# Three-product half-convolution extended to the second pass, with a smaller spilled set and a new second-pass block, bank and semaphore plan

A Trainium2 kernel in raw Bass, reviewed for correctness before it was run.

## The reference

~~~python
import numpy as np
import jax
import jax.numpy as jnp
def _softmax(x, axis=-1):
    return jax.nn.softmax(x, axis=axis)
def _gelu(x):
    return jax.nn.gelu(x, approximate=True)
def _silu(x):
    return jax.nn.silu(x)
def _sigmoid(x):
    return jax.nn.sigmoid(x)
def _layernorm(x, axis=-1, eps=1e-5):
    m = jnp.mean(x, axis=axis, keepdims=True)
    v = jnp.var(x, axis=axis, keepdims=True)
    return (x - m) / jnp.sqrt(v + eps)
def _scatter_add(tgt, idx, src, axis=0):
    return tgt.at[idx].add(src)
def _segment_sum(src, seg, n):
    return jax.ops.segment_sum(src, seg, n)
kernel_name = 'mk_conv_preact_d1_conv_nchw512_05ad7e'
def setup_inputs(seed: int = 0):
    np.random.seed(seed)
    _w = jnp.asarray
    def _rec_inputs():
        import jax
        import jax.numpy as jnp
        _gk = jax.random.key(seed)
        x = -8.268e-05 + 0.9999 * jax.random.normal(jax.random.fold_in(_gk, 1), (32, 512, 56, 56), jnp.float32)
        return x
    x = _rec_inputs()
    def _L0_conv_setup():
        import jax, jax.numpy as jnp
        import numpy as np
        IN_C = 512
        OUT_C = 512
        S = 1
        EPS = 1e-05
        key = jax.random.key(seed)
        k1, k2 = jax.random.split(key)
        x = jax.random.normal(k1, (32, IN_C, 56, 56), dtype=jnp.float32)
        conv = jax.random.normal(k2, (IN_C + (OUT_C - 1) * S, 1, 1), dtype=jnp.float32)
        gamma = jnp.ones((OUT_C,), dtype=jnp.float32)
        beta = jnp.zeros((OUT_C,), dtype=jnp.float32)
        return {'x': x, 'conv': conv, 'gamma': gamma, 'beta': beta}
    _L0_conv_all = _L0_conv_setup()
    _L0_conv_in = {k: v for k, v in _L0_conv_all.items() if k in ('conv', 'gamma', 'beta', )}
    del _L0_conv_all
    return {
        "x": x,
        "L0_conv_conv": _L0_conv_in["conv"],
        "L0_conv_gamma": _L0_conv_in["gamma"],
        "L0_conv_beta": _L0_conv_in["beta"],
    }
def reference(x, L0_conv_conv, L0_conv_gamma, L0_conv_beta):
    import jax
    import jax.numpy as jnp
    def _L0_conv_ref(x, conv, gamma, beta):
        import jax, jax.numpy as jnp
        import numpy as np
        IN_C = 512
        OUT_C = 512
        S = 1
        EPS = 1e-05
        idx = jnp.arange(IN_C)[None, :] + S * jnp.arange(OUT_C)[:, None]
        kernel = conv[:, 0, 0][idx]
        out = jnp.einsum('bchw,oc->bohw', x, kernel)
        mean = jnp.mean(out, axis=(0, 2, 3), keepdims=True)
        var = jnp.var(out, axis=(0, 2, 3), keepdims=True)
        out = (out - mean) * jax.lax.rsqrt(var + EPS)
        out = out * gamma[None, :, None, None] + beta[None, :, None, None]
        return jax.nn.relu(out)
    def _gn(v, G=32, eps=1e-5):
        B_, C_, H_, W_ = v.shape
        g = v.reshape(B_, G, C_ // G, H_, W_)
        m = jnp.mean(g, axis=(2, 3, 4), keepdims=True)
        s = jnp.var(g, axis=(2, 3, 4), keepdims=True)
        return ((g - m) / jnp.sqrt(s + eps)).reshape(v.shape)
    def _ln_c(v, eps=1e-6):
        m = jnp.mean(v, axis=1, keepdims=True)
        s = jnp.var(v, axis=1, keepdims=True)
        return (v - m) / jnp.sqrt(s + eps)
    def _ln_t(v, eps=1e-5):
        m = jnp.mean(v, axis=-1, keepdims=True)
        s = jnp.var(v, axis=-1, keepdims=True)
        return (v - m) / jnp.sqrt(s + eps)
    def _to_tokens(v):
        B_, C_, H_, W_ = v.shape
        return v.reshape(B_, C_, H_ * W_).transpose(0, 2, 1)
    def _from_tokens(t, like):
        B_, C_, H_, W_ = like.shape
        return t.transpose(0, 2, 1).reshape(B_, C_, H_, W_)
    x = x + _L0_conv_ref(_gn(x), L0_conv_conv, L0_conv_gamma, L0_conv_beta)
    return x
_drawn_inputs = setup_inputs
def setup_inputs(seed=0):
    import zlib
    import numpy as np
    out = dict(_drawn_inputs(seed))
    spreads = {'L0_conv_gamma': (1.0, 0.2), 'L0_conv_beta': (0.0, 0.1)}
    factors = {}
    for name, (base, spread) in spreads.items():
        noise = np.random.default_rng([zlib.crc32(name.encode()), seed]).standard_normal(out[name].shape)
        drawn = base * np.exp(spread * noise) if base else spread * noise
        out[name] = jnp.asarray(drawn.astype(out[name].dtype))
    for name, factor in factors.items():
        out[name] = (out[name] * factor).astype(out[name].dtype)
    return out
~~~

## The kernel before

This version passed the check below.

~~~python
from contextlib import ExitStack
import numpy as np
import concourse.bass as bass
from concourse import mybir
F32 = mybir.dt.float32
F16 = mybir.dt.float16
ALU = mybir.AluOpType
ACT = mybir.ActivationFunctionType
AX_X = mybir.AxisListType.X
P = 128
GROUPS = 32
GN_EPS = 1e-5
BN_EPS = 1e-5
G_SCALE = 64.0
W_MAX = 1024.0
SPILLED = (2, 4, 6, 9, 11, 13)
THREE = (0, 2, 3, 4, 6, 7, 9, 10, 11, 13)
STORE_LAG = 4
def conv_block_kernel(nc, x, conv, gamma, beta, group_avg, out):
    B, C, S = x.shape
    CT = C // P
    NCH = 7
    N = S // NCH
    PAIRS = B // 2
    U = 2 * NCH
    WCOLS = (2 * CT - 1) * P
    DCOLS = (CT - 1) * P
    NBANK = 7
    TAPS = conv.shape[0]
    NSP = len(SPILLED)
    FORMED = [l for l in range(U) if l not in SPILLED]
    NF = len(FORMED)
    assert NF % 2 == 0 and FORMED[:2] == [0, 1]
    NT = len(THREE)
    CH = CT // 2
    YS = 3
    YT = NSP // YS
    SPLITS = 3
    assert NSP % YS == 0 and NT % 2 == 0 and set(SPILLED) <= set(THREE)
    BLOCKS = []
    for l in range(U):
        if l in THREE:
            BLOCKS += [(l, "both", 0), (l, "both", 1), (l, "low", 0), (l, "high", 0), (l, "low", 1), (l, "high", 1)]
        else:
            BLOCKS += [(l, "whole", ot) for ot in range(CT)]
    NB = len(BLOCKS)
    FIRST = [min(b for b in range(NB) if BLOCKS[b][0] == l) for l in range(U)] + [NB]
    SUMS = [(0, "low", 0), (2, "high", 0), (1, "low", 1), (3, "high", 1)]
    RESULTS = []
    for l in range(U):
        if l in SPILLED:
            RESULTS.append((l, 0))
        else:
            r = FORMED.index(l) - 2
            RESULTS.append((FORMED[r], 0) if r >= 0 else (FORMED[r + NF], -1))
    PLACE = {l: q + (U if offset else 0) for q, (l, offset) in enumerate(RESULTS)}
    RELEASE = [PLACE[FORMED[r - 2]] + 1 - 2 - (U if r < 2 else 0) for r in range(NF)]
    pairs = "(j h) (t p) s -> j h p t s"
    x_v = x.rearrange(pairs, h=2, p=P)
    out_v = out.rearrange(pairs, h=2, p=P)
    y_scratch = nc.dram_tensor("y_scratch", (PAIRS, NSP, P, CT * N), F32, kind="Internal").ap()
    y_v = y_scratch.rearrange("j i p (t s) -> j i p t s", t=CT)
    hankel_src = bass.AP(conv.tensor, 0, [[1, P], [1, WCOLS]])
    conv_rows = bass.AP(conv.tensor, 0, [[0, P], [1, TAPS]])
    with ExitStack() as ctx:
        def sb(name, shape, dt=F32):
            return ctx.enter_context(nc.sbuf_tensor(name, shape, dt))
        def sem(name):
            return ctx.enter_context(nc.semaphore(name))
        xbuf = sb("xbuf", [P, 2, CT, S])
        split = sb("split", [P, SPLITS, 2, CT + CH, N], F16)
        y_sb = sb("y_sb", [P, YS, CT, N])
        work = sb("work", [P, 4 * CT * N])
        hankel = work[:, 0:WCOLS]
        diffs = work[:, WCOLS:WCOLS + 2 * DCOLS].rearrange("p (a u) -> p a u", a=2)
        taps = work[:, WCOLS + 2 * DCOLS:WCOLS + 2 * DCOLS + TAPS]
        chunks = work[:, :].rearrange("p (i t n) -> p i t n", i=4, t=CT)
        y_tmp = chunks[:, 0]
        both_sb = chunks[:, 1].rearrange("p (a t) n -> p a t n", a=2)
        x_sum = chunks[:, 2].rearrange("p (a t) n -> p a t n", a=2)
        g2 = chunks[:, 0:2]
        r2 = chunks[:, 2:4]
        w_hi = sb("w_hi", [P, WCOLS], F16)
        w_lo = sb("w_lo", [P, WCOLS], F16)
        d_hi = sb("d_hi", [P, 2, DCOLS], F16)
        d_lo = sb("d_lo", [P, 2, DCOLS], F16)
        gavg = sb("gavg", [P, P])
        gam = sb("gam", [P, CT])
        bet = sb("bet", [P, CT])
        w_scale = sb("w_scale", [P, 4])
        x_stats = sb("x_stats", [P, 2, CT, NCH, 6])
        x_mv = sb("x_mv", [P, CT, 2])
        g_mean = sb("g_mean", [P, CT])
        dev = sb("dev", [P, CT])
        dev2 = sb("dev2", [P, CT])
        g_e = sb("g_e", [P, CT])
        g_var = sb("g_var", [P, CT])
        g_std = sb("g_std", [P, CT])
        g_r = sb("g_r", [P, CT])
        g_t = sb("g_t", [P, CT])
        coef = sb("coef", [P, 2, 2, CT])
        coef_all = sb("coef_all", [P, B, 2, CT])
        y_stats = sb("y_stats", [P, CT, NCH, 6])
        y_mv = sb("y_mv", [P, CT, B, 2])
        y_mv1 = sb("y_mv1", [P, CT, 2])
        fence = sb("fence", [P, 1])
        m_stats = sb("m_stats", [P, CT, 6])
        m_mv = sb("m_mv", [P, CT, 2])
        v_sum = sb("v_sum", [P, CT])
        b_var = sb("b_var", [P, CT])
        b_std = sb("b_std", [P, CT])
        b_r = sb("b_r", [P, CT])
        b_t = sb("b_t", [P, CT])
        bn_a = sb("bn_a", [P, CT])
        bn_b = sb("bn_b", [P, CT])
        banks = [ctx.enter_context(nc.psum_tensor(f"y_ps{i}", [P, 512], F32)) for i in range(NBANK)]
        stat_ps = ctx.enter_context(nc.psum_tensor("stat_ps", [P, 512], F32))
        banks2 = banks + [stat_ps]
        conv_in = sem("conv_in")
        const_in = sem("const_in")
        x_in = [[sem(f"x_in_{h}_{k}") for k in range(NCH)] for h in range(2)]
        w_ready = sem("w_ready")
        mv_ready = sem("mv_ready")
        gm_ready = sem("gm_ready")
        ge_ready = sem("ge_ready")
        gv_ready = sem("gv_ready")
        var_ready = sem("var_ready")
        std_ready = sem("std_ready")
        coef_ready = sem("coef_ready")
        g_ready = sem("g_ready")
        hi_ready = sem("hi_ready")
        lo_ready = sem("lo_ready")
        lo1_ready = sem("lo1_ready")
        x_sum_ready = sem("x_sum_ready")
        sum_hi_ready = sem("sum_hi_ready")
        sum_lo_ready = sem("sum_lo_ready")
        y_done = sem("y_done")
        both_moved = sem("both_moved")
        y_summed = sem("y_summed")
        y_counted = sem("y_counted")
        y_out = [sem(f"y_out_{i}") for i in range(YS)]
        dve_link = sem("dve_link")
        bvar_ready = sem("bvar_ready")
        bstd_ready = sem("bstd_ready")
        bn_ready = sem("bn_ready")
        y_back = [sem(f"y_back_{i}") for i in range(YS)]
        coef2_ready = sem("coef2_ready")
        g2_ready = sem("g2_ready")
        hi2_ready = sem("hi2_ready")
        lo2_ready = sem("lo2_ready")
        y2_done = sem("y2_done")
        relu_ready = sem("relu_ready")
        spill_link = sem("spill_link")
        sum_ready = sem("sum_ready")
        out_done = [sem(f"out_done_{i}") for i in range(U)]
        block = ctx.enter_context(nc.Block())
        def cols(k):
            return slice(k * N, (k + 1) * N)
        @block.sync
        def _(sp):
            sp.dma_start(taps, conv_rows).then_inc(conv_in, 16)
            sp.dma_start(hankel, hankel_src).then_inc(conv_in, 16)
            sp.dma_start(gavg[:, :], group_avg).then_inc(const_in, 16)
            with nc.allow_non_contiguous_dma(reason="two vectors of 512 values"):
                sp.dma_start(gam[:, :], gamma.rearrange("(t p) -> p t", p=P)).then_inc(const_in, 16)
                sp.dma_start(bet[:, :], beta.rearrange("(t p) -> p t", p=P)).then_inc(const_in, 16)
            def at(view, i, base):
                return view[base] if type(i) is int else view[base:][i]
            def chunk(view, i, base, l):
                return at(view, i, base)[l // NCH][:, :, cols(l % NCH)]
            def load_x(i, base, l):
                h, k = l // NCH, l % NCH
                sp.dma_start(xbuf[:, h, :, cols(k)], chunk(x_v, i, base, l)).then_inc(x_in[h][k], 16)
            def store_y(i, base, l):
                spill = SPILLED.index(l)
                slot = spill % YS
                sp.wait_ge(y_summed, CT * (NT * (i + base) + THREE.index(l) + 1))
                sp.dma_start(at(y_v, i, base)[spill], y_sb[:, slot]).then_inc(y_out[slot], 16)
            for l in range(U):
                load_x(0, 0, l)
            def pair(i, base, first=False, last=False):
                for l in range(U):
                    lagged = (l - 2) % U
                    if lagged in SPILLED and not (first and l < 2):
                        store_y(i, base + (l - 2) // U, lagged)
                    sp.wait_ge(lo_ready, U * (i + base) + l + 1)
                    sp.wait_ge(lo1_ready, U * (i + base) + l + 1)
                    load_x(i, 0 if last else base + 1, l)
            pair(0, 0, first=True)
            with sp.Fori(0, PAIRS - 2) as i:
                pair(i, 1)
            pair(0, PAIRS - 1, last=True)
            for l in range(U - 2, U):
                if l in SPILLED:
                    store_y(0, PAIRS - 1, l)
            def load_y(i, base, spill):
                sp.dma_start(y_sb[:, spill % YS], at(y_v, i, base)[spill]).then_inc(y_back[spill % YS], 16)
            for slot in range(YS):
                sp.wait_ge(y_out[slot], 16 * YT * PAIRS)
                sp.wait_ge(y_counted, CT * (U * (PAIRS - 1) + SPILLED[NSP - YS + slot] + 1))
                load_y(0, 0, slot)
            def store_out(i, base, q):
                l, offset = RESULTS[q]
                sp.wait_ge(sum_ready, U * (i + base) - 2 + q + 1)
                sp.dma_start(chunk(out_v, i, base + offset, l),
                             xbuf[:, l // NCH, :, cols(l % NCH)]).then_inc(out_done[l], 16)
            def reload_x(i, base, l):
                sp.wait_ge(out_done[l], 16 * (i + base))
                load_x(i, base, l)
            def pair2(i, base, first=False, last=False):
                for q in range(U):
                    if first and q < 2:
                        continue
                    store_out(i, base, q)
                    if RESULTS[q][0] in SPILLED:
                        spill = SPILLED.index(RESULTS[q][0]) + YS
                        if spill < NSP:
                            load_y(i, base, spill)
                        elif not last:
                            load_y(i, base + 1, spill - NSP)
                    if q >= STORE_LAG and not (first and q < STORE_LAG + 2):
                        l, offset = RESULTS[q - STORE_LAG]
                        if not (last and offset == 0):
                            reload_x(i, base + offset + 1, l)
                    if q < STORE_LAG and not first:
                        l, offset = RESULTS[q - STORE_LAG + U]
                        reload_x(i, base + offset, l)
            pair2(0, 0, first=True)
            with sp.Fori(0, PAIRS - 2) as i:
                pair2(i, 1)
            pair2(0, PAIRS - 1, last=True)
            for q in range(2):
                store_out(0, PAIRS, q)
            for l in range(U):
                sp.wait_ge(out_done[l], 16 * PAIRS)
        @block.vector
        def _(dve):
            v = nc.vector
            links = [0, 0]
            def link(ins):
                links[1] += 1
                ins.then_inc(dve_link, 1)
                dve.wait_ge(dve_link, links[0] + links[1])
            def count_x(j, l):
                h, k = l // NCH, l % NCH
                dve.wait_ge(x_in[h][k], 16 * (j + 1))
                for ct in range(CT):
                    last = v.bn_stats(x_stats[:, h, ct, k, :], xbuf[:, h, ct, cols(k)])
                return last
            def pass_wait(source):
                v.tensor_copy(fence[:, :], source)
            def channel_moments(h):
                pass_wait(x_stats[:, h, 0, NCH - 1, 0:1])
                for ct in range(CT):
                    last = v.bn_aggr(x_mv[:, ct, :], x_stats[:, h, ct, :, :].rearrange("p k s -> p (k s)"))
                last.then_inc(mv_ready, 1)
            def second_moments(image):
                dve.wait_ge(gm_ready, image + 1)
                link(v.tensor_copy(g_mean[:, :], stat_ps[:, 0:CT]))
                link(v.tensor_tensor(dev[:, :], x_mv[:, :, 0], g_mean[:, :], ALU.subtract))
                link(v.tensor_tensor(dev2[:, :], dev[:, :], dev[:, :], ALU.mult))
                v.tensor_tensor(g_e[:, :], x_mv[:, :, 1], dev2[:, :], ALU.add).then_inc(ge_ready, 1)
            def variance(image):
                dve.wait_ge(gv_ready, image + 1)
                v.tensor_scalar(g_var[:, :], stat_ps[:, CT:2 * CT], GN_EPS, None, ALU.add).then_inc(var_ready, 1)
            def newton(r, t, var, std):
                link(v.reciprocal(r, std))
                link(v.tensor_tensor(t, r, r, ALU.mult))
                link(v.tensor_tensor(t, t, var, ALU.mult))
                link(v.tensor_scalar(t, t, -0.5, 1.5, ALU.mult, ALU.add))
            def coefficients(image, h):
                dve.wait_ge(std_ready, image + 1)
                newton(g_r[:, :], g_t[:, :], g_var[:, :], g_std[:, :])
                link(v.scalar_tensor_tensor(coef[:, h, 0, :], g_r[:, :], G_SCALE, g_t[:, :], ALU.mult, ALU.mult))
                link(v.scalar_tensor_tensor(coef[:, h, 1, :], g_mean[:, :], -1.0, coef[:, h, 0, :],
                                            ALU.mult, ALU.mult))
                v.tensor_copy(coef_all[:, image], coef[:, h]).then_inc(coef_ready, 1)
            def make_lo(h, k, place, n):
                dve.wait_ge(hi_ready, n + 1)
                v.tensor_tensor(split[:, place, 1, 0:CH], xbuf[:, h, 0:CH, cols(k)], split[:, place, 0, 0:CH],
                                ALU.subtract).then_inc(lo_ready, 1)
            def sum_y(j, l, first):
                t = THREE.index(l)
                y = y_sb[:, SPILLED.index(l) % YS] if l in SPILLED else y_tmp
                if l in SPILLED and not (first and SPILLED.index(l) < YS):
                    spill = SPILLED.index(l)
                    dve.wait_ge(y_out[spill % YS], 16 * (YT * j + spill // YS))
                for ot, kind, row in SUMS:
                    dve.wait_ge(both_moved, CH * (NT * j + t) + row + 1)
                    block = BLOCKS.index((l, kind, row))
                    dve.wait_ge(y_done, NB * j + block + 1)
                    v.tensor_tensor(y[:, ot, :], banks[block % NBANK][:, 0:N], both_sb[:, t % 2, row, :],
                                    ALU.add).then_inc(y_summed, 1)
            def count_y(j, l):
                if l in THREE:
                    y = y_sb[:, SPILLED.index(l) % YS] if l in SPILLED else y_tmp
                    for place, (ot, _, _) in enumerate(SUMS):
                        dve.wait_ge(y_summed, CT * (NT * j + THREE.index(l)) + place + 1)
                        v.bn_stats(y_stats[:, ot, l % NCH, :], y[:, ot, :]).then_inc(y_counted, 1)
                else:
                    for ot in range(CT):
                        block = FIRST[l] + ot
                        dve.wait_ge(y_done, NB * j + block + 1)
                        v.bn_stats(y_stats[:, ot, l % NCH, :],
                                   banks[block % NBANK][:, 0:N]).then_inc(y_counted, 1)
            def image_moments(image, n):
                dve.wait_ge(y_counted, CT * (n + 1))
                pass_wait(y_stats[:, 0, NCH - 1, 0:1])
                for ot in range(CT):
                    last = v.bn_aggr(y_mv1[:, ot, :], y_stats[:, ot, :, :].rearrange("p k s -> p (k s)"))
                link(last)
                return v.tensor_copy(y_mv[:, :, image, :], y_mv1[:, :, :])
            dve.wait_ge(conv_in, 32)
            link(v.tensor_reduce(w_scale[:, 0:1], taps, AX_X, ALU.max, apply_absolute_value=True))
            link(v.tensor_scalar(w_scale[:, 0:1], w_scale[:, 0:1], 1e-15, 1.0 / W_MAX, ALU.max, ALU.mult))
            link(v.reciprocal(w_scale[:, 1:2], w_scale[:, 0:1]))
            link(v.tensor_scalar(hankel, hankel, w_scale[:, 1:2], None, ALU.mult))
            v.tensor_tensor(diffs[:, 0], hankel[:, 0:DCOLS], hankel[:, CH * P:CH * P + DCOLS], ALU.subtract)
            v.tensor_tensor(diffs[:, 1], hankel[:, CT * P:CT * P + DCOLS], hankel[:, CH * P:CH * P + DCOLS],
                            ALU.subtract)
            link(v.tensor_copy(w_hi[:, :], hankel))
            link(v.tensor_copy(d_hi[:, :, :], diffs))
            v.tensor_tensor(w_lo[:, :], hankel, w_hi[:, :], ALU.subtract)
            v.tensor_tensor(d_lo[:, :, :], diffs, d_hi[:, :, :], ALU.subtract).then_inc(w_ready, 1)
            link(v.tensor_scalar(w_scale[:, 3:4], w_scale[:, 1:2], G_SCALE, None, ALU.mult))
            link(v.tensor_tensor(w_scale[:, 2:3], w_scale[:, 3:4], w_scale[:, 3:4], ALU.mult))
            link(v.tensor_scalar(w_scale[:, 2:3], w_scale[:, 2:3], BN_EPS, None, ALU.mult))
            for l in range(NCH):
                last = count_x(0, l)
            link(last)
            channel_moments(0)
            second_moments(0)
            variance(0)
            coefficients(0, 0)
            links[0], links[1] = links[0] + links[1], 0
            prologue_links = links[0] - 1
            AHEAD = 11
            LAST = (NCH - 1 - AHEAD) % NCH
            PER_IMAGE = 1 + 3 + 4 + 2 + 1
            def pair(j, first=False, last=False):
                for l in range(U):
                    h, k = l // NCH, l % NCH
                    n = U * j + l
                    image = 2 * j + h
                    if k == 0:
                        links[0], links[1] = prologue_links + PER_IMAGE * image, int(first and h == 0)
                    counted = range(l + AHEAD, l + AHEAD + 1)
                    if first and l <= LAST:
                        left = U - NCH + 1
                        counted = range(NCH + left * l // (LAST + 1), NCH + left * (l + 1) // (LAST + 1))
                    for c in counted:
                        if not (last and c >= U):
                            stats = count_x(j + c // U, c % U)
                            if c % NCH == NCH - 1:
                                link(stats)
                                channel_moments(c % U // NCH)
                    make_lo(h, k, l % SPLITS, n)
                    ahead = not (last and h == 1)
                    behind = (l - 2) % U
                    if behind in THREE and not (first and l < 2):
                        sum_y(j + (l - 2) // U, behind, first and l >= 2)
                    if not (first and l < 2):
                        count_y(j + (l - 2) // U, behind)
                    if ahead and k == LAST + 1:
                        second_moments(image + 1)
                    if ahead and k == LAST + 2:
                        variance(image + 1)
                    if ahead and k == LAST + 3:
                        coefficients(image + 1, 1 - h)
                        assert links[1] == PER_IMAGE
                    if k == 1 and not (first and h == 0):
                        image_moments(image - 1, n - 2)
            pair(0, first=True)
            with dve.Fori(1, PAIRS - 1) as j:
                pair(j)
            pair(PAIRS - 1, last=True)
            for l in range(U - 2, U):
                if l in THREE:
                    sum_y(PAIRS - 1, l, False)
                count_y(PAIRS - 1, l)
            links[0], links[1] = prologue_links + PER_IMAGE * (B - 1) + 1, 0
            link(image_moments(B - 1, U * PAIRS - 1))
            for ot in range(CT):
                last = v.bn_stats(m_stats[:, ot, :], y_mv[:, ot, :, 0])
            link(last)
            for ot in range(CT):
                v.bn_aggr(m_mv[:, ot, :], m_stats[:, ot, :])
            link(v.tensor_reduce(v_sum[:, :], y_mv[:, :, :, 1], AX_X, ALU.add))
            link(v.scalar_tensor_tensor(b_var[:, :], v_sum[:, :], 1.0 / B, m_mv[:, :, 1], ALU.mult, ALU.add))
            v.tensor_scalar(b_var[:, :], b_var[:, :], w_scale[:, 2:3], None, ALU.add).then_inc(bvar_ready, 1)
            def batch_coefficients():
                dve.wait_ge(bstd_ready, 1)
                newton(b_r[:, :], b_t[:, :], b_var[:, :], b_std[:, :])
                dve.wait_ge(const_in, 48)
                link(v.tensor_tensor(b_r[:, :], b_r[:, :], b_t[:, :], ALU.mult))
                link(v.tensor_tensor(bn_a[:, :], b_r[:, :], gam[:, :], ALU.mult))
                link(v.tensor_tensor(b_t[:, :], m_mv[:, :, 0], bn_a[:, :], ALU.mult))
                link(v.tensor_tensor(bn_b[:, :], bet[:, :], b_t[:, :], ALU.subtract))
                v.tensor_copy(fence[:, :], bn_b[:, 0:1]).then_inc(bn_ready, 1)
            def make_lo2(r, parity):
                dve.wait_ge(hi2_ready, r + 1)
                v.tensor_tensor(split[:, parity, 1, 0:CT], g2[:, parity], split[:, parity, 0, 0:CT],
                                ALU.subtract).then_inc(lo2_ready, 1)
            def add_formed(j, l):
                h, k, r = l // NCH, l % NCH, FORMED.index(l)
                dve.wait_ge(relu_ready, CT * (NF * j + r + 1))
                v.tensor_tensor(xbuf[:, h, :, cols(k)], xbuf[:, h, :, cols(k)], r2[:, r % 2],
                                ALU.add).then_inc(sum_ready, 1)
            def add_spilled(j, l):
                h, k, spill = l // NCH, l % NCH, SPILLED.index(l)
                slot = spill % YS
                dve.wait_ge(y_back[slot], 16 * (YT * j + spill // YS + 1))
                for ct in range(CT):
                    last = v.tensor_scalar(y_sb[:, slot, ct, :], y_sb[:, slot, ct, :], bn_a[:, ct:ct + 1],
                                           bn_b[:, ct:ct + 1], ALU.mult, ALU.add)
                last.then_inc(spill_link, 1)
                dve.wait_ge(spill_link, NSP * j + spill + 1)
                dve.wait_ge(x_in[h][k], 16 * (PAIRS + j + 1))
                v.scalar_tensor_tensor(xbuf[:, h, :, cols(k)], y_sb[:, slot], 0.0, xbuf[:, h, :, cols(k)],
                                       ALU.max, ALU.add).then_inc(sum_ready, 1)
            def pair2(j, first=False):
                for l in range(U):
                    done, offset = RESULTS[l]
                    if l in SPILLED:
                        add_spilled(j, l)
                        continue
                    r = FORMED.index(l)
                    if not (first and r < 2):
                        add_formed(j + offset, done)
                    make_lo2(NF * j + r, r % 2)
                    if first and r == 0:
                        batch_coefficients()
            pair2(0, first=True)
            with dve.Fori(1, PAIRS) as j:
                pair2(j)
            for l in FORMED[-2:]:
                add_formed(PAIRS - 1, l)
        @block.gpsimd
        def _(pool):
            p = nc.gpsimd
            def pair(j, first=False):
                for l in range(U):
                    h, k, n = l // NCH, l % NCH, U * j + l
                    if l in THREE:
                        t = THREE.index(l)
                        pool.wait_ge(g_ready, n + 1)
                        if not (first and t < 2):
                            pool.wait_ge(sum_hi_ready, NT * j + t - 1)
                        p.tensor_tensor(x_sum[:, t % 2], xbuf[:, h, 0:CH, cols(k)], xbuf[:, h, CH:, cols(k)],
                                        ALU.add).then_inc(x_sum_ready, 1)
                        pool.wait_ge(sum_hi_ready, NT * j + t + 1)
                        p.tensor_tensor(split[:, l % SPLITS, 1, CT:], x_sum[:, t % 2],
                                        split[:, l % SPLITS, 0, CT:], ALU.subtract).then_inc(sum_lo_ready, 1)
                    pool.wait_ge(hi_ready, n + 1)
                    p.tensor_tensor(split[:, l % SPLITS, 1, CH:CT], xbuf[:, h, CH:, cols(k)],
                                    split[:, l % SPLITS, 0, CH:CT], ALU.subtract).then_inc(lo1_ready, 1)
            pool.wait_ge(w_ready, 1)
            pair(0, first=True)
            with pool.Fori(1, PAIRS) as j:
                pair(j)
        @block.scalar
        def _(act):
            a = nc.scalar
            def std(image):
                act.wait_ge(var_ready, image + 1)
                a.activation(g_std[:, :], g_var[:, :], ACT.Sqrt).then_inc(std_ready, 1)
            def normalise(j, l):
                h, k = l // NCH, l % NCH
                if k == 0:
                    act.wait_ge(coef_ready, 2 * j + h + 1)
                for ct in range(CT):
                    last = a.activation(xbuf[:, h, ct, cols(k)], xbuf[:, h, ct, cols(k)], ACT.Identity,
                                        bias=coef[:, h, 1, ct:ct + 1], scale=coef[:, h, 0, ct:ct + 1])
                last.then_inc(g_ready, 1)
            def make_hi(j, l, first):
                h, k, n = l // NCH, l % NCH, U * j + l
                if l in THREE:
                    act.wait_ge(x_sum_ready, NT * j + THREE.index(l) + 1)
                if l >= SPLITS:
                    act.wait_ge(y_done, NB * j + FIRST[l - SPLITS + 1])
                elif not first:
                    before = max(c for c in range(U) if c % SPLITS == l)
                    act.wait_ge(y_done, NB * (j - 1) + FIRST[before + 1])
                if l in THREE:
                    a.copy(split[:, l % SPLITS, 0, CT:], x_sum[:, THREE.index(l) % 2]).then_inc(sum_hi_ready, 1)
                act.wait_ge(g_ready, n + 1)
                a.copy(split[:, l % SPLITS, 0, 0:CT], xbuf[:, h, :, cols(k)]).then_inc(hi_ready, 1)
            def move_both(j, l, reused):
                t = THREE.index(l)
                if reused:
                    act.wait_ge(y_summed, CT * (NT * j + t - 1))
                for row in range(CH):
                    block = BLOCKS.index((l, "both", row))
                    act.wait_ge(y_done, NB * j + block + 1)
                    a.copy(both_sb[:, t % 2, row, :], banks[block % NBANK][:, 0:N]).then_inc(both_moved, 1)
            std(0)
            normalise(0, 0)
            def pair(j, first=False, last=False):
                for l in range(U):
                    if (l - 2) % U in THREE and not (first and l < 2):
                        move_both(j + (l - 2) // U, (l - 2) % U, not (first and THREE.index((l - 2) % U) < 2))
                    make_hi(j, l, first)
                    ahead = not (last and l >= NCH)
                    if l % NCH == 5 and ahead:
                        std(2 * j + l // NCH + 1)
                    if not (last and l == U - 1):
                        normalise(j + (l + 1) // U, (l + 1) % U)
            pair(0, first=True)
            with act.Fori(1, PAIRS - 1) as j:
                pair(j)
            pair(PAIRS - 1, last=True)
            for l in range(U - 2, U):
                if l in THREE:
                    move_both(PAIRS - 1, l, True)
            def fetch_coefficients(image, h):
                a.copy(coef[:, h], coef_all[:, image]).then_inc(coef2_ready, 1)
            def normalise2(j, l):
                h, k, r = l // NCH, l % NCH, FORMED.index(l)
                act.wait_ge(x_in[h][k], 16 * (PAIRS + j + 1))
                for ct in range(CT):
                    last = a.activation(g2[:, r % 2, ct, :], xbuf[:, h, ct, cols(k)], ACT.Identity,
                                        bias=coef[:, h, 1, ct:ct + 1], scale=coef[:, h, 0, ct:ct + 1])
                last.then_inc(g2_ready, 1)
            def make_hi2(n, parity, early):
                act.wait_ge(g2_ready, n + 1)
                if not early:
                    act.wait_ge(y2_done, CT * (n - 1))
                a.copy(split[:, parity, 0, 0:CT], g2[:, parity]).then_inc(hi2_ready, 1)
            def relu(j, l, early):
                r = FORMED.index(l)
                n = NF * j + r
                if not early:
                    act.wait_ge(sum_ready, U * j + RELEASE[r])
                for ot in range(CT):
                    block = CT * r + ot
                    act.wait_ge(y2_done, CT * n + ot + 1)
                    a.activation(r2[:, r % 2, ot, :], banks2[block % len(banks2)][:, 0:N], ACT.Relu,
                                 bias=bn_b[:, ot:ot + 1], scale=bn_a[:, ot:ot + 1]).then_inc(relu_ready, 1)
            def pair2(j, first=False):
                for l in FORMED:
                    h, r = l // NCH, FORMED.index(l)
                    if r == 0 or FORMED[r - 1] // NCH != h:
                        fetch_coefficients(2 * j + h, h)
                        act.wait_ge(coef2_ready, 2 * j + h + 1)
                    n = NF * j + r
                    if not (first and r < 2):
                        act.wait_ge(lo2_ready, n - 1)
                    normalise2(j, l)
                    if first and r == 2:
                        act.wait_ge(bn_ready, 1)
                    if not (first and r < 2):
                        done, offset = RESULTS[l]
                        relu(j + offset, done, first and r < 4)
                    make_hi2(n, r % 2, first and r < 2)
                    if first and r == 0:
                        act.wait_ge(bvar_ready, 1)
                        a.activation(b_std[:, :], b_var[:, :], ACT.Sqrt).then_inc(bstd_ready, 1)
            act.wait_ge(y_done, NB * PAIRS)
            act.wait_ge(y_counted, CT * U * PAIRS)
            pair2(0, first=True)
            with act.Fori(1, PAIRS) as j:
                pair2(j)
            for l in FORMED[-2:]:
                relu(PAIRS - 1, l, False)
        @block.tensor
        def _(pe):
            t = nc.tensor
            def group_means(image):
                pe.wait_ge(mv_ready, image + 1)
                t.matmul(stat_ps[:, 0:CT], gavg[:, :], x_mv[:, :, 0], start=True, stop=True).then_inc(gm_ready, 1)
            def group_variances(image):
                pe.wait_ge(ge_ready, image + 1)
                t.matmul(stat_ps[:, CT:2 * CT], gavg[:, :], g_e[:, :], start=True, stop=True).then_inc(gv_ready, 1)
            def form(ps, parity, ot):
                for ct in range(CT):
                    tile = slice((ct + ot) * P, (ct + ot + 1) * P)
                    hi, lo = split[:, parity, 0, ct, :], split[:, parity, 1, ct, :]
                    t.matmul(ps, w_hi[:, tile], hi, start=(ct == 0), stop=False)
                    t.matmul(ps, w_hi[:, tile], lo, start=False, stop=False)
                    last = t.matmul(ps, w_lo[:, tile], hi, start=False, stop=(ct == CT - 1))
                return last
            def form_half(ps, parity, kind, row):
                if kind == "both":
                    base, w = CT, [(w[:, CH * P:]) for w in (w_hi, w_lo)]
                else:
                    side = int(kind == "high")
                    base, w = side * CH, [w[:, side] for w in (d_hi, d_lo)]
                for c in range(CH):
                    tile = slice((c + row) * P, (c + row + 1) * P)
                    hi, lo = split[:, parity, 0, base + c, :], split[:, parity, 1, base + c, :]
                    t.matmul(ps, w[0][:, tile], hi, start=(c == 0), stop=False)
                    t.matmul(ps, w[0][:, tile], lo, start=False, stop=False)
                    last = t.matmul(ps, w[1][:, tile], hi, start=False, stop=(c == CH - 1))
                return last
            def products(j, l, first):
                pe.wait_ge(lo_ready, U * j + l + 1)
                pe.wait_ge(lo1_ready, U * j + l + 1)
                if l in THREE:
                    pe.wait_ge(sum_lo_ready, NT * j + THREE.index(l) + 1)
                for block in range(FIRST[l], FIRST[l + 1]):
                    earlier = [b for b in range(block) if b % NBANK == block % NBANK]
                    before = [b for b in range(NB) if b % NBANK == block % NBANK]
                    if earlier:
                        bank_free(j, earlier[-1])
                    elif not first:
                        bank_free(j - 1, before[-1])
                    _, kind, row = BLOCKS[block]
                    ps = banks[block % NBANK][:, 0:N]
                    place = l % SPLITS
                    mm = form(ps, place, row) if kind == "whole" else form_half(ps, place, kind, row)
                    mm.then_inc(y_done, 1)
            def bank_free(j, block):
                l, kind, row = BLOCKS[block]
                if kind == "whole":
                    pe.wait_ge(y_counted, CT * (U * j + l) + row + 1)
                elif kind == "both":
                    pe.wait_ge(both_moved, CH * (NT * j + THREE.index(l)) + row + 1)
                else:
                    place = [(kind, row) == (k, r) for _, k, r in SUMS].index(True)
                    pe.wait_ge(y_summed, CT * (NT * j + THREE.index(l)) + place + 1)
            def products2(r, n, early):
                pe.wait_ge(lo2_ready, n + 1)
                for ot in range(CT):
                    block = CT * r + ot
                    if not (early and block < len(banks2)):
                        pe.wait_ge(relu_ready, CT * n + ot + 1 - len(banks2))
                    form(banks2[block % len(banks2)][:, 0:N], r % 2, ot).then_inc(y2_done, 1)
            pe.wait_ge(const_in, 48)
            group_means(0)
            group_variances(0)
            pe.wait_ge(w_ready, 1)
            def pair(j, first=False, last=False):
                for l in range(U):
                    h, k = l // NCH, l % NCH
                    if k == 2 and not (last and h == 1):
                        group_means(2 * j + h + 1)
                    if k == 3 and not (last and h == 1):
                        group_variances(2 * j + h + 1)
                    products(j, l, first)
            pair(0, first=True)
            with pe.Fori(1, PAIRS - 1) as j:
                pair(j)
            pair(PAIRS - 1, last=True)
            pe.wait_ge(y_counted, CT * U * PAIRS)
            def pair2(j, first=False):
                for r in range(NF):
                    products2(r, NF * j + r, first)
            pair2(0, first=True)
            with pe.Fori(1, PAIRS) as j:
                pair2(j)
def kernel(x, L0_conv_conv, L0_conv_gamma, L0_conv_beta):
    import concourse.bacc as bacc
    from concourse.bass_utils import run_bass_kernel_spmd
    B, C, H, W = x.shape
    members = C // GROUPS
    group_avg = np.kron(np.eye(P // members), np.full((members, members), 1.0 / members)).astype(np.float32)
    arrays = {
        "x": np.ascontiguousarray(x).reshape(B, C, H * W),
        "conv": np.ascontiguousarray(L0_conv_conv).reshape(-1),
        "gamma": np.ascontiguousarray(L0_conv_gamma),
        "beta": np.ascontiguousarray(L0_conv_beta),
        "group_avg": group_avg,
    }
    nc = bacc.Bacc("TRN2", target_bir_lowering=False, num_devices=1)
    aps = [nc.dram_tensor(n, a.shape, F32, kind="ExternalInput").ap() for n, a in arrays.items()]
    out = nc.dram_tensor("out", (B, C, H * W), F32, kind="ExternalOutput").ap()
    conv_block_kernel(nc, *aps, out)
    r = run_bass_kernel_spmd(nc, [arrays], core_ids=[0])
    return r.results[0]["out"].reshape(B, C, H, W)
~~~

## The change

The second pass recomputes the convolution for chunks whose first-pass output was not kept in DRAM. The change spills four chunks per pair instead of six, in two `y_sb` slots, and forms four of the ten recomputed chunks (`THREE2`) with the cheaper both/low/high products. GpSimd builds the half sums and their low parts. ScalarE applies the affine to the shared "both" product, and VectorE adds the scaled low or high product before the ReLU and the residual add.

~~~diff
--- before.py
+++ after.py
@@ -12,10 +12,11 @@
 GN_EPS = 1e-5
 BN_EPS = 1e-5
 G_SCALE = 64.0
 W_MAX = 1024.0
-SPILLED = (2, 4, 6, 9, 11, 13)
+SPILLED = (3, 6, 10, 13)
 THREE = (0, 2, 3, 4, 6, 7, 9, 10, 11, 13)
+THREE2 = (1, 4, 8, 11)
 STORE_LAG = 4
 def conv_block_kernel(nc, x, conv, gamma, beta, group_avg, out):
     B, C, S = x.shape
     CT = C // P
@@ -30,22 +31,29 @@
     NSP = len(SPILLED)
     FORMED = [l for l in range(U) if l not in SPILLED]
     NF = len(FORMED)
     assert NF % 2 == 0 and FORMED[:2] == [0, 1]
-    NT = len(THREE)
+    NT, NT2 = len(THREE), len(THREE2)
     CH = CT // 2
-    YS = 3
+    YS = 2
     YT = NSP // YS
     SPLITS = 3
     assert NSP % YS == 0 and NT % 2 == 0 and set(SPILLED) <= set(THREE)
-    BLOCKS = []
-    for l in range(U):
-        if l in THREE:
-            BLOCKS += [(l, "both", 0), (l, "both", 1), (l, "low", 0), (l, "high", 0), (l, "low", 1), (l, "high", 1)]
-        else:
-            BLOCKS += [(l, "whole", ot) for ot in range(CT)]
+    def blocks_of(chunks, three):
+        blocks = []
+        for l in chunks:
+            if l in three:
+                blocks += [(l, "both", 0), (l, "both", 1), (l, "low", 0), (l, "high", 0), (l, "low", 1),
+                           (l, "high", 1)]
+            else:
+                blocks += [(l, "whole", ot) for ot in range(CT)]
+        first = [[b[0] for b in blocks].index(l) for l in chunks] + [len(blocks)]
+        return blocks, first
+    BLOCKS, FIRST = blocks_of(range(U), THREE)
     NB = len(BLOCKS)
-    FIRST = [min(b for b in range(NB) if BLOCKS[b][0] == l) for l in range(U)] + [NB]
+    BLOCKS2, FIRST2 = blocks_of(FORMED, THREE2)
+    NB2 = len(BLOCKS2)
+    assert NB2 % (NBANK + 1) == 0 and set(THREE2) <= set(FORMED)
     SUMS = [(0, "low", 0), (2, "high", 0), (1, "low", 1), (3, "high", 1)]
     RESULTS = []
     for l in range(U):
         if l in SPILLED:
@@ -69,18 +77,19 @@
             return ctx.enter_context(nc.semaphore(name))
         xbuf = sb("xbuf", [P, 2, CT, S])
         split = sb("split", [P, SPLITS, 2, CT + CH, N], F16)
         y_sb = sb("y_sb", [P, YS, CT, N])
-        work = sb("work", [P, 4 * CT * N])
+        work = sb("work", [P, 5 * CT * N])
         hankel = work[:, 0:WCOLS]
         diffs = work[:, WCOLS:WCOLS + 2 * DCOLS].rearrange("p (a u) -> p a u", a=2)
         taps = work[:, WCOLS + 2 * DCOLS:WCOLS + 2 * DCOLS + TAPS]
-        chunks = work[:, :].rearrange("p (i t n) -> p i t n", i=4, t=CT)
+        chunks = work[:, :].rearrange("p (i t n) -> p i t n", i=5, t=CT)
         y_tmp = chunks[:, 0]
         both_sb = chunks[:, 1].rearrange("p (a t) n -> p a t n", a=2)
         x_sum = chunks[:, 2].rearrange("p (a t) n -> p a t n", a=2)
         g2 = chunks[:, 0:2]
         r2 = chunks[:, 2:4]
+        x_sum2 = chunks[:, 4].rearrange("p (a t) n -> p a t n", a=2)
         w_hi = sb("w_hi", [P, WCOLS], F16)
         w_lo = sb("w_lo", [P, WCOLS], F16)
         d_hi = sb("d_hi", [P, 2, DCOLS], F16)
         d_lo = sb("d_lo", [P, 2, DCOLS], F16)
@@ -148,9 +157,13 @@
         g2_ready = sem("g2_ready")
         hi2_ready = sem("hi2_ready")
         lo2_ready = sem("lo2_ready")
         y2_done = sem("y2_done")
+        x_sum2_ready = sem("x_sum2_ready")
+        sum_hi2_ready = sem("sum_hi2_ready")
+        sum_lo2_ready = sem("sum_lo2_ready")
         relu_ready = sem("relu_ready")
+        bn_summed = sem("bn_summed")
         spill_link = sem("spill_link")
         sum_ready = sem("sum_ready")
         out_done = [sem(f"out_done_{i}") for i in range(U)]
         block = ctx.enter_context(nc.Block())
@@ -402,11 +415,22 @@
                 v.tensor_tensor(split[:, parity, 1, 0:CT], g2[:, parity], split[:, parity, 0, 0:CT],
                                 ALU.subtract).then_inc(lo2_ready, 1)
             def add_formed(j, l):
                 h, k, r = l // NCH, l % NCH, FORMED.index(l)
-                dve.wait_ge(relu_ready, CT * (NF * j + r + 1))
-                v.tensor_tensor(xbuf[:, h, :, cols(k)], xbuf[:, h, :, cols(k)], r2[:, r % 2],
-                                ALU.add).then_inc(sum_ready, 1)
+                xk = xbuf[:, h, :, cols(k)]
+                if l not in THREE2:
+                    dve.wait_ge(relu_ready, CT * (NF * j + r + 1))
+                    v.tensor_tensor(xk, xk, r2[:, r % 2], ALU.add).then_inc(sum_ready, 1)
+                    return
+                for place, (ot, kind, row) in enumerate(SUMS):
+                    block = BLOCKS2.index((l, kind, row))
+                    dve.wait_ge(relu_ready, CT * (NF * j + r) + place + 1)
+                    dve.wait_ge(y2_done, NB2 * j + block + 1)
+                    v.scalar_tensor_tensor(r2[:, r % 2, ot, :], banks2[block % len(banks2)][:, 0:N],
+                                           bn_a[:, ot:ot + 1], r2[:, r % 2, ot, :],
+                                           ALU.mult, ALU.add).then_inc(bn_summed, 1)
+                dve.wait_ge(bn_summed, CT * (NT2 * j + THREE2.index(l) + 1))
+                v.scalar_tensor_tensor(xk, r2[:, r % 2], 0.0, xk, ALU.max, ALU.add).then_inc(sum_ready, 1)
             def add_spilled(j, l):
                 h, k, spill = l // NCH, l % NCH, SPILLED.index(l)
                 slot = spill % YS
                 dve.wait_ge(y_back[slot], 16 * (YT * j + spill // YS + 1))
@@ -457,8 +481,22 @@
             pool.wait_ge(w_ready, 1)
             pair(0, first=True)
             with pool.Fori(1, PAIRS) as j:
                 pair(j)
+            def pair2(j, first=False):
+                for l in THREE2:
+                    r, t = FORMED.index(l), THREE2.index(l)
+                    pool.wait_ge(g2_ready, NF * j + r + 1)
+                    if not (first and t < 2):
+                        pool.wait_ge(sum_hi2_ready, NT2 * j + t - 1)
+                    p.tensor_tensor(x_sum2[:, t % 2], g2[:, r % 2, 0:CH], g2[:, r % 2, CH:],
+                                    ALU.add).then_inc(x_sum2_ready, 1)
+                    pool.wait_ge(sum_hi2_ready, NT2 * j + t + 1)
+                    p.tensor_tensor(split[:, r % 2, 1, CT:], x_sum2[:, t % 2], split[:, r % 2, 0, CT:],
+                                    ALU.subtract).then_inc(sum_lo2_ready, 1)
+            pair2(0, first=True)
+            with pool.Fori(1, PAIRS) as j:
+                pair2(j)
         @block.scalar
         def _(act):
             a = nc.scalar
             def std(image):
@@ -520,22 +558,31 @@
                 for ct in range(CT):
                     last = a.activation(g2[:, r % 2, ct, :], xbuf[:, h, ct, cols(k)], ACT.Identity,
                                         bias=coef[:, h, 1, ct:ct + 1], scale=coef[:, h, 0, ct:ct + 1])
                 last.then_inc(g2_ready, 1)
-            def make_hi2(n, parity, early):
-                act.wait_ge(g2_ready, n + 1)
-                if not early:
-                    act.wait_ge(y2_done, CT * (n - 1))
-                a.copy(split[:, parity, 0, 0:CT], g2[:, parity]).then_inc(hi2_ready, 1)
+            def make_hi2(j, l, first):
+                r = FORMED.index(l)
+                if l in THREE2:
+                    act.wait_ge(x_sum2_ready, NT2 * j + THREE2.index(l) + 1)
+                if r >= 2:
+                    act.wait_ge(y2_done, NB2 * j + FIRST2[r - 1])
+                elif not first:
+                    act.wait_ge(y2_done, NB2 * (j - 1) + FIRST2[r - 1 + NF])
+                if l in THREE2:
+                    a.copy(split[:, r % 2, 0, CT:], x_sum2[:, THREE2.index(l) % 2]).then_inc(sum_hi2_ready, 1)
+                act.wait_ge(g2_ready, NF * j + r + 1)
+                a.copy(split[:, r % 2, 0, 0:CT], g2[:, r % 2]).then_inc(hi2_ready, 1)
             def relu(j, l, early):
                 r = FORMED.index(l)
-                n = NF * j + r
                 if not early:
                     act.wait_ge(sum_ready, U * j + RELEASE[r])
-                for ot in range(CT):
-                    block = CT * r + ot
-                    act.wait_ge(y2_done, CT * n + ot + 1)
-                    a.activation(r2[:, r % 2, ot, :], banks2[block % len(banks2)][:, 0:N], ACT.Relu,
+                if l in THREE2:
+                    tiles, func = [(ot, BLOCKS2.index((l, "both", row))) for ot, _, row in SUMS], ACT.Identity
+                else:
+                    tiles, func = [(ot, BLOCKS2.index((l, "whole", ot))) for ot in range(CT)], ACT.Relu
+                for ot, block in tiles:
+                    act.wait_ge(y2_done, NB2 * j + block + 1)
+                    a.activation(r2[:, r % 2, ot, :], banks2[block % len(banks2)][:, 0:N], func,
                                  bias=bn_b[:, ot:ot + 1], scale=bn_a[:, ot:ot + 1]).then_inc(relu_ready, 1)
             def pair2(j, first=False):
                 for l in FORMED:
                     h, r = l // NCH, FORMED.index(l)
@@ -550,9 +597,9 @@
                         act.wait_ge(bn_ready, 1)
                     if not (first and r < 2):
                         done, offset = RESULTS[l]
                         relu(j + offset, done, first and r < 4)
-                    make_hi2(n, r % 2, first and r < 2)
+                    make_hi2(j, l, first)
                     if first and r == 0:
                         act.wait_ge(bvar_ready, 1)
                         a.activation(b_std[:, :], b_var[:, :], ACT.Sqrt).then_inc(bstd_ready, 1)
             act.wait_ge(y_done, NB * PAIRS)
@@ -570,25 +617,25 @@
                 t.matmul(stat_ps[:, 0:CT], gavg[:, :], x_mv[:, :, 0], start=True, stop=True).then_inc(gm_ready, 1)
             def group_variances(image):
                 pe.wait_ge(ge_ready, image + 1)
                 t.matmul(stat_ps[:, CT:2 * CT], gavg[:, :], g_e[:, :], start=True, stop=True).then_inc(gv_ready, 1)
-            def form(ps, parity, ot):
+            def form(ps, place, ot):
                 for ct in range(CT):
                     tile = slice((ct + ot) * P, (ct + ot + 1) * P)
-                    hi, lo = split[:, parity, 0, ct, :], split[:, parity, 1, ct, :]
+                    hi, lo = split[:, place, 0, ct, :], split[:, place, 1, ct, :]
                     t.matmul(ps, w_hi[:, tile], hi, start=(ct == 0), stop=False)
                     t.matmul(ps, w_hi[:, tile], lo, start=False, stop=False)
                     last = t.matmul(ps, w_lo[:, tile], hi, start=False, stop=(ct == CT - 1))
                 return last
-            def form_half(ps, parity, kind, row):
+            def form_half(ps, place, kind, row):
                 if kind == "both":
                     base, w = CT, [(w[:, CH * P:]) for w in (w_hi, w_lo)]
                 else:
                     side = int(kind == "high")
                     base, w = side * CH, [w[:, side] for w in (d_hi, d_lo)]
                 for c in range(CH):
                     tile = slice((c + row) * P, (c + row + 1) * P)
-                    hi, lo = split[:, parity, 0, base + c, :], split[:, parity, 1, base + c, :]
+                    hi, lo = split[:, place, 0, base + c, :], split[:, place, 1, base + c, :]
                     t.matmul(ps, w[0][:, tile], hi, start=(c == 0), stop=False)
                     t.matmul(ps, w[0][:, tile], lo, start=False, stop=False)
                     last = t.matmul(ps, w[1][:, tile], hi, start=False, stop=(c == CH - 1))
                 return last
@@ -617,15 +664,31 @@
                     pe.wait_ge(both_moved, CH * (NT * j + THREE.index(l)) + row + 1)
                 else:
                     place = [(kind, row) == (k, r) for _, k, r in SUMS].index(True)
                     pe.wait_ge(y_summed, CT * (NT * j + THREE.index(l)) + place + 1)
-            def products2(r, n, early):
-                pe.wait_ge(lo2_ready, n + 1)
-                for ot in range(CT):
-                    block = CT * r + ot
-                    if not (early and block < len(banks2)):
-                        pe.wait_ge(relu_ready, CT * n + ot + 1 - len(banks2))
-                    form(banks2[block % len(banks2)][:, 0:N], r % 2, ot).then_inc(y2_done, 1)
+            def products2(j, r, first):
+                pe.wait_ge(lo2_ready, NF * j + r + 1)
+                if FORMED[r] in THREE2:
+                    pe.wait_ge(sum_lo2_ready, NT2 * j + THREE2.index(FORMED[r]) + 1)
+                for block in range(FIRST2[r], FIRST2[r + 1]):
+                    if block >= len(banks2):
+                        bank2_free(j, block - len(banks2))
+                    elif not first:
+                        bank2_free(j - 1, block - len(banks2) + NB2)
+                    _, kind, row = BLOCKS2[block]
+                    ps = banks2[block % len(banks2)][:, 0:N]
+                    mm = form(ps, r % 2, row) if kind == "whole" else form_half(ps, r % 2, kind, row)
+                    mm.then_inc(y2_done, 1)
+            def bank2_free(j, block):
+                l, kind, row = BLOCKS2[block]
+                tiles = CT * (NF * j + FORMED.index(l))
+                if kind == "whole":
+                    pe.wait_ge(relu_ready, tiles + row + 1)
+                elif kind == "both":
+                    pe.wait_ge(relu_ready, tiles + 1 + max(p for p, s in enumerate(SUMS) if s[2] == row))
+                else:
+                    place = [(kind, row) == (k, r) for _, k, r in SUMS].index(True)
+                    pe.wait_ge(bn_summed, CT * (NT2 * j + THREE2.index(l)) + place + 1)
             pe.wait_ge(const_in, 48)
             group_means(0)
             group_variances(0)
             pe.wait_ge(w_ready, 1)
@@ -643,9 +706,9 @@
             pair(PAIRS - 1, last=True)
             pe.wait_ge(y_counted, CT * U * PAIRS)
             def pair2(j, first=False):
                 for r in range(NF):
-                    products2(r, NF * j + r, first)
+                    products2(j, r, first)
             pair2(0, first=True)
             with pe.Fori(1, PAIRS) as j:
                 pair2(j)
 def kernel(x, L0_conv_conv, L0_conv_gamma, L0_conv_beta):
~~~

## The check

The check is the build for the chip, then a run in the instruction-level simulator with its race detector on. The run must end, and the outputs must be finite and agree with the reference within bounds. The ways it can end:

A. it passes
B. a data race: two accesses to the same memory (SBUF, PSUM or DRAM) that nothing orders, a PSUM bank conflict among them
C. a semaphore race: a wait that different increments can meet, or an increment or clear that is not ordered with a wait and can change what the wait sees
D. deadlock or hang: instructions wait on each other for ever, whether the build finds the cycle, the simulator stops, or the run times out
E. NaN or inf turns up in an output or on the way
F. wrong values: finite, but they differ from the reference by more than the check allows
G. a read of memory that was never written or still holds another tile's data, or an access out of bounds
H. the build refuses the kernel: no space, an operand or instruction that the hardware rules do not allow, or a check of the builder such as low-precision accumulation
I. the chip stops the program with an error

## The review, before the run

Constants: CT=4, U=14, N=448, PAIRS=16. FORMED=[0,1,2,4,5,7,8,9,11,12], so NF=10. NT2=4, NSP=4, YS=2, YT=2, NB2=4·6+6·4=48, and FIRST2=[0,4,10,14,20,24,28,34,38,44,48]. All asserts hold.

**Space.** `y_sb` loses 7168 bytes per partition and `work` gains 7168. `x_sum2` is chunk 4, which nothing in the first pass aliases: hankel, diffs and taps end at column 2687, and each chunk has 1792 columns.

**PSUM banks, second pass.** Block b reuses the bank of b-8, and 48 is a multiple of 8, so the wrap to j-1 is right.
- "whole" banks are read by ScalarE, and the wait is `tiles + row + 1`.
- A "both" bank is read twice by ScalarE, at places 0,1 for row 0 and 2,3 for row 1. The `max(p ...)` wait gives tiles+2 and tiles+4, which is correct.
- low/high banks are read only by VectorE, and the `bn_summed` place matches SUMS order.

No bank is therefore touched by two engines without a semaphore. The Trainium skill's PSUM page makes such an overlap an error. It also allows a VectorE instruction only one PSUM tensor input, and the new `scalar_tensor_tensor` has exactly one.

**Deadlock.**
- r1's blocks 8,9 need relu(r0), at ScalarE step 2.
- r2's blocks 12,13 need relu(r1) on the both banks, at step 3, which needs only blocks 4,5.
- r3's blocks 14–17 need `bn_summed` of chunk 1, done before `make_lo2` of r3. Blocks 18,19 need relu(r2), at step 4, one step before relu(r3).
- r6 needs relu(r5) for 32,33, and r8 needs relu(r7) for 42,43. Both come a step before `make_hi2` asks for the finished chunk.
- r9 needs relu(r8), in the next trip or the tail.
- The next r0 needs `bn_summed` of chunk 11, which VectorE does before its `make_lo2`.

No cycle was found.

**split, g2, x_sum2.**
- `make_hi2` waits for r-2 through FIRST2[r-1], or FIRST2[9] and FIRST2[10] of the previous trip. The low-part writers follow `hi2_ready` and `sum_hi2_ready`.
- GpSimd's read of `g2` finishes before ScalarE's `x_sum2_ready` wait, two chunks before the overwrite.
- `x_sum2[t % 2]` is rewritten after `sum_hi2_ready` ≥ NT2·j+t-1, which is the right count.

**r2 and xbuf.** RELEASE = [-1,0,1,3,4,6,7,8,10,11] matches the `sum_ready` order for the new RESULTS. In-place sums in `r2` wait for `relu_ready` per place. The final max/add waits for all four `bn_summed`, covering VectorE's own read-after-write.

**Stores and reloads.**
- Each `y_out` slot receives 2·16 stores, matching `16 * YT * PAIRS`.
- Each `y_back` load in `pair2` follows the `sum_ready` of the slot's last reader.
- Reload targets hold: chunk 11 of pair j is reloaded after result q=4 and needed at l=11; chunk 12 after q=5.
- First-pass `y_sb` reuse (3→10, 6→13) waits on `y_out`.

**Numerics.** both+low gives rows 0,1 and both+high gives rows 2,3, as in the first pass. ReLU follows the full affine. The fp16 range is the same as the first pass already uses.

**Least trust: `y_tmp`.** It now serves chunks 0,2,4,7,9,11, some only two steps apart. The write of chunk 9 over chunk 7's `bn_stats` input is usually separated by the links in `second_moments`. In the last pair with h=1, `ahead` is false and those links vanish. `sum_y(9)` place 0 waits for block 50, which reuses the bank of block 43 and so implies only `y_summed` of chunk 7, not `y_counted`. That write-after-read rests on VectorE program order alone.

The reader and writer are on one engine. The Trainium skill calls VectorE's queue strict FIFO and warns about same-engine read-after-write, not this direction. Eight VectorE instructions lie between the pair: three `bn_stats` of chunk 7, `make_lo(10)`, four `bn_stats` of chunk 8; then `make_lo(11)` as a ninth. Other reuses have a link, or the `y_summed` wait in `count_y(10)`. A detector that demands a semaphore even here would report a race, which is the main residual risk.

Chances: A 79%, B 10%, C 1%, D 4%, E 1%, F 2%, G 1%, H 1%, I 1%.

Forecast: A.

## The result

The version failed with a data race.

~~~text
RaceCondition: Single-core race (core 0)
WRITE(work) without proper synchronization with prior op READ(work) which is DVE instruction #3356, but this WRITE is only synchronized with DVE instructions through #3355.
Prior Instruction I-2263 : DVE BNStats wait:S[y_summed]>=621 out=[dt.float32@y_stats_set:[[168, 128], [1, 6]]] in=[dt.float32@work_set:[[8960, 128], [1, 448]]]  update:S[y_counted]++1
Current Instruction I-2284 : DVE TensorTensor wait:S[y_done]>=1191 out=[dt.float32@work_set:[[8960, 128], [1, 448]]] in=[dt.float32@y_ps1_set:[[512, 128], [1, 448]], dt.float32@work_set+1792:[[8960, 128], [1, 448]]] op=AluOpType.add  update:S[y_summed]++1
~~~

## The repair

A later version passed the same check. Against the failing version:

~~~diff
--- before.py
+++ after.py
@@ -298,6 +298,8 @@
                 if l in SPILLED and not (first and SPILLED.index(l) < YS):
                     spill = SPILLED.index(l)
                     dve.wait_ge(y_out[spill % YS], 16 * (YT * j + spill // YS))
+                if l not in SPILLED and not (first and l == 0):
+                    dve.wait_ge(y_counted, CT * (U * j + l))
                 for ot, kind, row in SUMS:
                     dve.wait_ge(both_moved, CH * (NT * j + t) + row + 1)
                     block = BLOCKS.index((l, kind, row))
~~~

## Why

**What changed.** In the first pass, `y = y_sb[:, SPILLED.index(l) % YS] if l in SPILLED else y_tmp` sends every three-product chunk that is not spilled to the single buffer `y_tmp`, which is `chunks[:, 0]` of `work`. With the old `SPILLED`, those chunks were 0, 3, 7 and 10. With `SPILLED = (3, 6, 10, 13)` they are 0, 2, 4, 7, 9 and 11, so chunk 9 now overwrites what chunk 7 left, two steps later.

**Decoding the message.** The read waits for `y_summed` >= 621. `count_y` waits for `CT * (NT * j + THREE.index(l)) + place + 1`, and 621 = 4·(10·15 + 5) + 1. That is pair j=15, the last one, chunk 7, place 0, which reads `y_tmp` row 0.

The write waits for `y_done` >= 1191. NB is 10·6 + 4·4 = 76, and 76·15 + 50 + 1 = 1191. Block 50 is chunk 9, "low", row 0, in bank 50 % 7 = 1, which matches `y_ps1`. The write is `sum_y` for chunk 9, place 0, into the same row.

**Why nothing orders them.** The DVE order is:
- step l=9: `sum_y` and `count_y` of chunk 7;
- step l=10: `make_lo`, then `count_y` of chunk 8;
- step l=11: `make_lo`, then `sum_y` of chunk 9.

One path of semaphore evidence reaching the write runs through PE. Block 50 reuses the bank of block 43, which is chunk 7 "high" row 1, so `bank_free` waited for `y_summed` at place 3 of chunk 7. That increment belongs to the last add of `sum_y(7)`, the instruction just before the first `bn_stats` of `count_y(7)`. This is the message's "only synchronized with DVE instructions through #3355", with the read at #3356.

The first PE wait on `y_counted` of chunk 8 comes at block 51, which reuses the bank of block 44. That is one block too late for place 0. Place 1 uses block 51 and is covered.

**Why only the last pair.** In the other pairs, `second_moments` runs at k=3 (l=10), after `count_y` of chunk 8. Its `link` waits on a later DVE instruction and so covers the read. In the last pair, `ahead = not (last and h == 1)` is false at l=10 and that link is absent.

**Why the earlier version passed.** The next writer of `y_tmp` after chunk 7 there was chunk 10. Its first add needs block 56. PE issues block 54 before it, after waiting for `y_counted` at block 47, the end of chunk 8.

**The repair.** Before the adds of any unspilled chunk it inserts `dve.wait_ge(y_counted, CT * (U * j + l))`. For j=15, l=9 the value is 4·(210 + 9) = 876. The offending `bn_stats` makes increment 4·(210 + 7) + 1 = 869. Reaching 876 therefore means that every statistic through chunk 8 has finished.

The wait cannot hang, because those `count_y` calls come earlier in the DVE program. The guard `not (first and l == 0)` skips only the wait whose value would be 0. This adds a real completion order between reader and writer, so it is a cure rather than a silenced check. Every line of the repair serves this.

A narrower wait, `CT * (U * j + 7) + 1` at chunk 9 only, should also do; not run.

## On a chip

The evidence suggests that mainly the checker objects, but no chip run is shown. Reader and writer are on VectorE with nine VectorE instructions between them, and the Trainium skill's VectorE page describes a pipeline flush after each operation; its measured same-engine hazard is a stale read after a write, removed by one intervening operation. It gives no guarantee for a write after a read, so harm is not ruled out: if the write did overtake, channel tile 0 of image 31 would get wrong statistics.

## The review in hindsight

The review found the exact place and then chose another letter. It named chunk 9 over chunk 7 in the last pair, the missing links, and that block 50 "implies only `y_summed` of chunk 7, not `y_counted`".

The wrong step was to let this decide: "The reader and writer are on one engine. The Trainium skill calls VectorE's queue strict FIFO and warns about same-engine read-after-write, not this direction." That argues about the chip, while the check is a detector that wants a semaphore.

The code hinted at the detector's rule. DVE waits on its own semaphores throughout: `link`, `dve.wait_ge(y_counted, CT * (n + 1))` in `image_moments`, and the `y_summed` wait in `count_y`. The earlier version, which passed, also had a semaphore path for each reuse of `y_tmp`: block 54 or its like gave `y_counted` before the next overwrite. Comparing old and new reuse distances and then walking the last pair would have shown one reuse left with no semaphore path, while the others still had one. That deserved far more than 10%.

## What to carry to other kernels

When a change shifts which loop steps share a scratch buffer, list each writer after each reader again and find the semaphore value that proves the read finished, even when both are on one engine. An order that came for free through another engine's bank wait can vanish when the reuse distance shrinks by one step. Walk the first and last trips separately, since links that exist in the steady loop may be switched off there. Program order on VectorE alone did not satisfy this race detector.
